# A change to a kernel

A Trainium2 kernel in raw Bass. Each change is traced through the code before it is run; then its result is given, and at the end why.

## The inputs

From the reference program:

~~~python
kernel_name = 'mk_seq_preln_d1_jaxref_r2_e58ca8'
~~~

The reference program's inputs, by name, type and shape:

~~~text
L0_attn_x: float32 [16, 1024, 512]
L0_attn_A_log: float32 [512, 16]
L0_attn_D: float32 [512]
L0_attn_x_proj_w: float32 [96, 512]
L0_attn_dt_proj_w: float32 [512, 64]
L0_attn_dt_proj_b: float32 [512]
L0_ffn_attention_mask: float32 [4, 1, 2048, 2048]
L0_ffn_position_ids: int32 [4, 2048]
L0_ffn_router_w: float32 [512, 1]
L0_ffn_router_b: float32 [1]
L0_ffn_wq: float32 [512, 512]
L0_ffn_wk: float32 [512, 512]
L0_ffn_wv: float32 [512, 512]
L0_ffn_wo: float32 [512, 512]
L0_ffn_w1: float32 [512, 2048]
L0_ffn_w2: float32 [2048, 512]
L0_ffn_ln1: float32 [512]
L0_ffn_ln2: float32 [512]
~~~

## The kernel

This version passes the check below. Parts that the changes do not touch are left out, as marked.

~~~python
from contextlib import ExitStack
import numpy as np
import concourse.bass as bass
from concourse import mybir
ALU = mybir.AluOpType
ACT = mybir.ActivationFunctionType
F32 = mybir.dt.float32
BF16 = mybir.dt.bfloat16
I32 = mybir.dt.int32
U32 = mybir.dt.uint32
AX = mybir.AxisListType
P = 128
EPS = 1e-5
B, L, D, N, R = 16, 1024, 512, 16, 64
CH = 32
NT = P // CH
CHUNKS = D // CH
GROUPS = N // NT
TILES = CHUNKS * GROUPS
# ... lines 20 to 26 stand in the diff
PROJECT = (((10, 0), (10, 0), (10, 1), (10, 1)), ((10, 3), (11, 0), (11, 0), (11, 1)))
COPY_PROJ = ((10, 3), (11, 3))
SUMS1 = {(5, 1): range(0, 2), (5, 2): range(2, 4), (5, 3): range(4, 8), (6, 0): range(8, 10), (6, 1): range(10, 12), (6, 2): range(12, 14), (6, 3): range(14, 17)}
# ... lines 30 to 54 stand in the diff
               x1_dram, w_dram, out, nb_run=B):
    with ExitStack() as ctx:
        def sb(name, shape, dt=F32):
            return ctx.enter_context(nc.sbuf_tensor(name, shape, dt))
        def ps(name, shape, dt=F32):
            return ctx.enter_context(nc.psum_tensor(name, shape, dt))
        def sem(name):
            return semaphores.enter_context(nc.semaphore(name))
        decay = ps("decay", [P, 2, L])
        dx = ps("dx", [P, L])
# ... lines 65 to 73 left out
        a_neg = sb("a_neg", [P, CHUNKS * GROUPS])
        rw = sb("rw", [P, D])
        rb = sb("rb", [P, 1])
        xr = sb("xr", [P, 2, TC, D])
        xh = sb("xh", [P, 2, D])
        xhT = sb("xhT", [P, 3, 2, L])
        xpT = sb("xpT", [P, L])
        te = sb("te", [P, L])
        tu = sb("tu", [P, L])
        delT = sb("delT", [P, KD, L])
        dxT = sb("dxT", [P, KD, L])
        bmat = sb("bmat", [P, GROUPS, L])
        cmat = sb("cmat", [P, GROUPS, L])
        junk = sb("junk", [P, D], BF16)
        wcol = sb("wcol", [P, B * TC])
        wrow = te[:, 0:P]
        eps = sb("eps", [P, 1])
        squares = sb("squares", [P, 2, 2, D], BF16)
        r1 = sb("r1", [P, 9, TC])
        r2 = sb("r2", [P, 9, TC])
        m1 = sb("m1", [P, 3, TC])
        m2 = sb("m2", [P, 3, TC])
        inp = sb("inp", [P, GROUPS, L])
        hid = sb("hid", [P, GROUPS, L])
# ... lines 98 to 107 left out
        b_in = [sem(f"b_in_{g}") for g in range(GROUPS)]
        c_in = [sem(f"c_in_{g}") for g in range(GROUPS)]
        del_rep = [sem("del_rep_even"), sem("del_rep_odd")]
        dx_rep = [sem("dx_rep_even"), sem("dx_rep_odd")]
        repeating = sem("repeating")
        refining = sem("refining")
        a_exp = sem("a_exp")
        a_ready = sem("a_ready")
        dx_ready = sem("dx_ready")
        decay_ready = sem("decay_ready")
        inp_ready = sem("inp_ready")
        hid_ready = sem("hid_ready")
        ch_ready = sem("ch_ready")
        ch_summed = sem("ch_summed")
        ysb_ready = sem("ysb_ready")
        yt_ready = sem("yt_ready")
        y_added = sem("y_added")
# ... lines 125 to 131 stand in the diff
        ln2 = sem("ln2")
        ln2_act = sem("ln2_act")
        xh_ready = sem("xh_ready")
        eps_ready = sem("eps_ready")
        dx_made = [sem(f"dx_made_{k}") for k in range(KD)]
# ... lines 137 to 142 stand in the diff
        NCONST = 9
# ... lines 144 to 150 stand in the diff
            body(0, 0)
            if nb_run > 2:
                with eng.Fori(1, nb_run - 2, 2) as i:
                    body(i, 1)
                    body(i + 1, 0)
            body(nb_run - 1, 1)
        def is_last(b):
            return isinstance(b, int) and b == nb_run - 1
        block = ctx.enter_context(nc.Block())
        @block.sync
        def _(sp):
            HT = TC // 2
            def load_x(b, par, h):
                if has(b, 2):
                    sp.wait_ge(out_done[h], b * 16 - 16)
                sp.dma_start(xr[:, par, h * HT:(h + 1) * HT],
                             x[b].rearrange("(t p) d -> p t d", p=P)[:, h * HT:(h + 1) * HT])\
                    .then_inc(x_in[par][h], 16)
            def store_x1(b, par):
                sp.wait_ge(y_added, b * CHUNKS + CHUNKS)
                sp.dma_start(x1_dram[b].rearrange("(t p) d -> p t d", p=P), xr[:, par]).then_inc(x1_out, 16)
            def store_out(b, par, h):
                sp.wait_ge(out_made, b * TC + (h + 1) * HT)
                sp.dma_start(out[b].rearrange("(t p) d -> p t d", p=P)[:, h * HT:(h + 1) * HT],
                             xr[:, par, h * HT:(h + 1) * HT]).then_inc(out_done[h], 16)
            def repeat(b, c):
                k, r = c // NT, CH * (c % NT)
                if r == 0:
                    sp.wait_ge(dx_made[k], b + 1)
# ... lines 180 to 187 stand in the diff
                    sp.wait_ge(decay_ready, tile(b, c - 1, 0))
                for n in range(NT):
                    sp.dma_start(delr[n * CH:(n + 1) * CH, c % 2], delT[r:r + CH, k]).then_inc(del_rep[c % 2], 16)
            def store_bc(b):
                sp.wait_ge(aux_emptied, b * NUSE + TC + 2)
                sp.sem_inc(repeating, 1)
                if has(b, 1):
                    for s in b_in + c_in:
                        sp.wait_ge(s, b * 16 * NT)
                sp.dma_start(bc_dram, xpT[R:R + 2 * N]).then_inc(bc_out, 16)
            def spread(b, g, which):
                if g == 0 and which == 0:
# ... lines 200 to 207 stand in the diff
                        sp.wait_ge(ch_ready, tile(b - 1, CHUNKS - 1, g) + 1)
                row = which * N + g * NT
                for n in range(NT):
                    sp.dma_start((bmat, cmat)[which][n * CH:(n + 1) * CH, g],
                                 bc_dram[row + n:row + n + 1].to_broadcast([CH, L]))\
                        .then_inc((b_in, c_in)[which][g], 16)
            for h in range(2):
                load_x(0, 0, h)
            for dst, src in ((ident[:], ident_c), (nsum[:], nsum_c), (xproj[:], w_xproj), (dtw[:], w_dt),
                             (dtb[:], dt_b), (dcol[:], D_col), (a_neg[:], A_log), (rw[:], router_w),
                             (rb[:], router_b)):
                sp.dma_start(dst, src).then_inc(consts_in, 16)
            store_bc(0)
            for g in range(GROUPS):
# ... lines 222 to 224 left out
            for g in range(GROUPS):
                spread(0, g, 1)
            def body(b, par):
                final = is_last(b)
                for c in range(CHUNKS):
                    if c < CHUNKS - 2:
                        repeat(b, c + 2)
                    elif not final:
                        repeat(b + 1, c + 2 - CHUNKS)
                    if has(b, 1):
# ... lines 235 to 238 left out
                    if final:
                        continue
# ... lines 241 to 244 left out
                    if c in (14, 15):
                        for g in range(GROUPS):
                            spread(b + 1, g, c - 14)
            batches(sp, body)
            store_x1(nb_run - 1, 1)
            for h in range(2):
                store_out(nb_run - 1, 1, h)
            sp.wait_ge(wrow_ready, 1)
            sp.dma_start(w_dram.rearrange("b (t p) -> (b t) p", p=P)[0:nb_run * TC], wrow[0:nb_run * TC])\
                .then_inc(w_out, 16)
            sp.wait_ge(w_out, 16)
            sp.wait_ge(bc_out, 16 * nb_run)
            sp.wait_ge(x1_out, 16 * nb_run)
            for h in range(2):
                sp.wait_ge(out_done[h], 16 * nb_run)
        @block.tensor
        def _(pe):
            def aux_free(b, key):
                u = USE[key]
                if has(b, 1) or u > 0:
                    pe.wait_ge(aux_emptied, b * NUSE + u)
# ... lines 266 to 272 stand in the diff
                last.then_inc(aux_full, 1)
            def project(b, par, h, ks=range(KD)):
                if 0 in ks:
                    aux_free(b, ("proj", h))
                for k in ks:
                    last = pe.matmul(aux[0:R + 2 * N, :], xproj[:, k, :],
                                     xhT[:, xhat_slot(k, par)[0], xhat_slot(k, par)[1], h * HALF:(h + 1) * HALF],
                                     start=(k == 0), stop=(k == KD - 1))
                if KD - 1 in ks:
# ... lines 282 to 286 left out
            def sum_states(b, par, c, g):
                if g == 0 and (has(b, 1) or c > 0):
                    pe.wait_ge(y_added, b * CHUNKS + c)
                k = c // NT
                if g == 0:
                    i, j = xhat_slot(k, par)
                    for q in range(4):
                        pe.matmul(ps_y[q * CH:(q + 1) * CH, 0:2 * P],
                                  dskip[:, k, c % NT * CH:(c % NT + 1) * CH],
                                  xhT[:, i, j, q * 2 * P:(q + 1) * 2 * P], start=True, stop=False)
                pe.wait_ge(ch_ready, tile(b, c, g) + 1)
                for q in range(4):
                    last = pe.matmul(ps_y[q * CH:(q + 1) * CH, 0:2 * P], nsum[:],
                                     ch[:, g % 2, q * 2 * P:(q + 1) * 2 * P],
                                     start=False, stop=(g == GROUPS - 1))
                last.then_inc(ch_summed, 1)
            def turn_y(b, c):
                pe.wait_ge(ysb_ready, b * CHUNKS + c + 1)
# ... lines 305 to 308 left out
            for t in range(TC):
# ... lines 310 to 316 left out
            def body(b, par):
                final = is_last(b)
                for c in range(CHUNKS):
                    if c > 0:
                        turn_y(b, c - 1)
                    elif has(b, 1):
                        turn_y(b - 1, CHUNKS - 1)
                    for g in range(GROUPS):
                        sum_states(b, par, c, g)
                        for h, at in ((0, (-1, 3)), (1, (0, 0))):
                            if (c, g) == (Z3 + at[0], at[1]):
                                step_size(b, 3, h)
                            for k in range(3):
                                if (c, g) == (Z[k] + at[0], at[1]) and not final:
                                    step_size(b + 1, k, h)
                        if final:
                            continue
                        for t in range(TC):
                            if TURN[t] == (c, g):
                                turn_xhat(b + 1, t)
                        for h in range(2):
                            for k in range(KD):
                                if PROJECT[h][k] == (c, g):
# ... lines 340 to 346 stand in the diff
        def _(act):
            def aux_filled(b, key):
                act.wait_ge(aux_full, b * NUSE + USE[key] + 1)
            def normalise(b, par, t):
                if t == 0:
                    act.wait_ge(ln1, b * LN1 + LN1)
                if t >= 2:
                    act.wait_ge(aux_full, b * NUSE + t - 1)
                elif has(b, 1):
                    act.wait_ge(aux_full, b * NUSE - NUSE + TC - 1 + t)
                nc.scalar.activation(xh[:, t % 2, :], xr[:, par, t, :], ACT.Identity, scale=r1[:, 4, t:t + 1],
                                     bias=r1[:, 6, t:t + 1]).then_inc(xh_ready, 1)
            def copy_xhat(b, par, t):
                aux_filled(b, ("xhat", t))
                if t == 0 and has(b, 1):
                    for k in range(2):
                        act.wait_ge(dx_made[k], b)
                if t == 0 and has(b, 2):
                    for k in range(2, KD):
                        act.wait_ge(dx_made[k], b - 1)
                nc.scalar.activation(xhT[:, 0:2 + par:1 + par, :, t * P:(t + 1) * P],
                                     aux[:].rearrange("p (a k t) -> p a k t", a=2, k=2),
                                     ACT.Copy).then_inc(aux_emptied, 1)
            def copy_proj(b, h):
                aux_filled(b, ("proj", h))
                if has(b, 1) and h == 0:
                    act.wait_ge(bc_out, b * 16)
                nc.scalar.activation(xpT[0:R + 2 * N, h * HALF:(h + 1) * HALF], aux[0:R + 2 * N],
                                     ACT.Copy).then_inc(aux_emptied, 1)
# ... lines 376 to 382 stand in the diff
                            act.wait_ge(s, (b * (CHUNKS // 2) - CHUNKS // 2 + 2 * k + 2) * 16 * NT)
                half = slice(h * HALF, (h + 1) * HALF)
                aux_filled(b, ("z", k, h))
                nc.scalar.activation(te[:, half], aux[:], ACT.Abs, bias=dtb[:, k:k + 1]).then_inc(z_act, 1)
                nc.scalar.activation(dxT[:, k, half], aux[:], ACT.Relu, bias=dtb[:, k:k + 1])\
                    .then_inc(aux_emptied, 1)
            def exp_log(b, k):
# ... lines 390 to 398 stand in the diff
                n = b * LN_ACT
                for i in steps:
                    if i in (8, 9):
                        act.wait_ge(chain_act, n + i)
                    elif has(b, 1) or i >= 2:
                        act.wait_ge(chain_act, n + max(i - 1, 0))
                    if i < 8:
                        nc.scalar.activation(squares[:, norm, i % 2], xr[:, par, i, :], ACT.Identity,
                                             accum_out=m[:, 0, i:i + 1]).then_inc(chain_act, 1)
                    elif i == 8:
                        nc.scalar.activation(m[:, 1, :], m[:, 0, :], ACT.Copy, scale=-1.0 / D).then_inc(chain_act, 1)
                    else:
                        t = i - 9
                        nc.scalar.activation(squares[:, norm, i % 2], xr[:, par, t, :], ACT.Square,
                                             bias=m[:, 1, t:t + 1], accum_out=m[:, 2, t:t + 1])\
                            .then_inc(chain_act, 1)
            def ln1_sums(b, par, steps):
                if 0 in steps:
                    for h in range(2):
                        act.wait_ge(x_in[par][h], (b - par) * 8 + 16)
                    if has(b, 1):
                        act.wait_ge(ln1, b * LN1)
                sums(b, par, steps, 0, m1, ln1_act)
                if 16 in steps:
                    rstd(b, ln1_act, r1, m1)
            def ln2_sums(b, par, steps):
                if 0 in steps:
# ... lines 426 to 432 stand in the diff
            def rstd(b, chain_act, r, m):
                n = b * LN_ACT + 17
                act.wait_ge(chain_act, n)
                nc.scalar.activation(r[:, 0, :], m[:, 2, :], ACT.Identity, scale=1.0 / D, bias=eps[:])\
                    .then_inc(chain_act, 1)
                act.wait_ge(chain_act, n + 1)
                nc.scalar.activation(r[:, 1, :], r[:, 0, :], ACT.Ln).then_inc(chain_act, 1)
                act.wait_ge(chain_act, n + 2)
# ... lines 441 to 448 stand in the diff
            def exp_decay(b, c, g):
                if has(b, 1) or c * GROUPS + g >= 2:
                    act.wait_ge(hid_ready, tile(b, c, g) - 1)
                if g == 0:
                    act.wait_ge(del_rep[c % 2], (b * (CHUNKS // 2) + c // 2 + 1) * 16 * NT)
                i = c * GROUPS + g
                nc.scalar.activation(decay[:, g % 2, :], delr[:, c % 2, :], ACT.Exp, scale=a_neg[:, i:i + 1])\
                    .then_inc(decay_ready, 1)
            def copy_dx(b, c):
                act.wait_ge(dx_rep[c % 2], (b * (CHUNKS // 2) + c // 2 + 1) * 16 * NT)
                if has(b, 1) or c >= 1:
                    act.wait_ge(inp_ready, inputs(b, c, 0))
                nc.scalar.activation(dx[:], dxr[:, c % 2, :], ACT.Copy).then_inc(dx_ready, 1)
            def copy_y(b, c):
                act.wait_ge(ch_summed, tile(b, c, GROUPS - 1) + 1)
                if has(b, 1) or c >= 1:
                    act.wait_ge(yt_ready, b * CHUNKS + c)
# ... lines 466 to 476 left out
            for t in range(TC):
                copy_xhat(0, 0, t)
                if t + 2 < TC:
# ... lines 480 to 490 left out
            def beside(b, par, c, place):
# ... lines 492 to 497 left out
                if has(b, 1):
# ... lines 499 to 502 left out
                    for t in range(TC):
# ... lines 504 to 512 left out
                for t in range(TC):
                    if COPY_XHAT[t] == at:
                        copy_xhat(b + 1, 1 - par, t)
                        if t + 2 < TC:
# ... lines 517 to 520 left out
                if c in Z and place == 1:
                    z_half(b + 1, Z.index(c), 0)
                if c in Z and place == 3:
                    z_half(b + 1, Z.index(c), 1)
                    exp_log(b + 1, Z.index(c))
            def body(b, par):
                final = is_last(b)
                for c in range(CHUNKS):
                    nxt = (b, c + 1) if c < CHUNKS - 1 else (b + 1, 0)
# ... lines 530 to 532 left out
                    elif has(b, 1):
                        copy_y(b - 1, CHUNKS - 1)
                    exp_decay(b, c, 2)
                    exp_decay(b, c, 3)
                    if not (final and c == CHUNKS - 1):
                        copy_dx(*nxt)
                    beside(b, par, c, 1)
                    for g in (0, 1):
                        if not (final and c == CHUNKS - 1):
                            exp_decay(*nxt, g)
                        beside(b, par, c, 2 + g)
            batches(act, body)
            last = nb_run - 1
            copy_y(last, CHUNKS - 1)
            copy_rw(last)
            ln2_sums(last, 1, range(17))
            for t in range(TC):
# ... lines 550 to 574 stand in the diff
                if c == 0:
                    dve.wait_ge(b_in[g], (b + 1) * 16 * NT)
                if has(b, 1) or c > 0:
                    dve.wait_ge(hid_ready, tile(b, c, g) - GROUPS + 1)
# ... lines 579 to 586 stand in the diff
                    dve.wait_ge(ch_ready, tile(b, c, g) - GROUPS + 1)
                nc.vector.tensor_tensor_scan(hid[:, g, :], decay[:, g % 2, :], inp[:, g, :],
                                             0.0, ALU.mult, ALU.add).then_inc(hid_ready, 1)
            def add_y(b, par, c):
                dve.wait_ge(yt_ready, b * CHUNKS + c + 1)
                if c == 0:
                    dve.wait_ge(xh_ready, b * TC + TC)
                x1 = xr[:, par, :, c * CH:(c + 1) * CH].rearrange("p (q t) d -> p t q d", t=2)
                y = ps_y[:, 2 * P:4 * P].rearrange("p (t q d) -> p t q d", t=2, q=4)
                nc.vector.tensor_tensor(x1, x1, y, ALU.add).then_inc(y_added, 1)
# ... lines 597 to 642 stand in the diff
                            elif has(b, 1):
# ... lines 644 to 650 stand in the diff
                            make_input(b + 1, 0, g)
            batches(dve, body)
            last = nb_run - 1
            add_y(last, 1, CHUNKS - 1)
            for h in range(2):
                router(last, 1, h)
            dve.wait_ge(wt_ready, 1)
            nc.vector.tensor_copy(wrow[0:nb_run * TC], aux[0:nb_run * TC, 0:P]).then_inc(wrow_ready, 1)
        @block.gpsimd
        def _(pool):
            def newton(b, m, r, chain, chain_act, per):
# ... lines 662 to 667 left out
                pool.sem_inc(refining, 1)
                nc.gpsimd.tensor_scalar(r[:, 3, :], r[:, 5, :], -0.5, 1.5, ALU.mult, ALU.add).then_inc(chain, 1)
                pool.wait_ge(chain, n + 3)
                nc.gpsimd.tensor_tensor(r[:, 4, :], r[:, 2, :], r[:, 3, :], ALU.mult).then_inc(chain, 1)
                pool.wait_ge(chain, n + 4)
                nc.gpsimd.tensor_tensor(r[:, 6, :], m[:, 1, :], r[:, 4, :], ALU.mult).then_inc(chain, 1)
            def ln1_finish(b):
                if has(b, 1):
                    pool.wait_ge(xh_ready, b * TC)
                newton(b, m1, r1, ln1, ln1_act, LN1)
# ... lines 678 to 700 stand in the diff
                    for g in range(GROUPS):
                        pool.wait_ge(hid_ready, tile(b, c, g) + 1)
                        if c == 0:
                            pool.wait_ge(c_in[g], (b + 1) * 16 * NT)
                        if has(b, 1) or c * GROUPS + g >= 2:
# ... lines 706 to 726 stand in the diff
BM, SM = 4, 2048
LOWEST = -3.0e38
MAGIC = 12582912.0
TWO_PI_HI = 6.28125
TWO_PI_LO = 2 * np.pi - TWO_PI_HI
MLP = {"h2T", "up0", "up1", "up2", "up3", "gT0", "gT1", "gT2", "gT3", "down"}
AHEAD = ("hnT", "v")
BANK_USES = {
    "t0": ["up0", "up2", "GT0", "gT0", "gT2", "hnT", "v"],
# ... lines 736 to 741 left out
def use_number(i, use):
    bank = BANK_OF[use]
    uses = BANK_USES[bank]
    ahead = len(AHEAD) if bank == "t0" else 0
    if isinstance(i, int) and i == -1:
        return AHEAD.index(use)
    if isinstance(i, int) and i == 0:
        return ahead + [u for u in uses if u not in MLP].index(use)
    skipped = sum(u in MLP for u in uses)
    if isinstance(i, int) and i == B:
        return i * len(uses) - skipped + [u for u in uses if u in MLP].index(use)
    return ahead + i * len(uses) - skipped + uses.index(use)
def ffn_phase(nc, semaphores, w_dram, x1_dram, out, mask, pos, wq, wk, wv, wo, w1, w2, ln1, ln2, ident_c, sel16_c, token_c,
              batch_c, inv_c):
    with ExitStack() as ctx:
        def sb(name, shape, dt=F32):
            return ctx.enter_context(nc.sbuf_tensor(name, shape, dt))
        def sem(name):
            return semaphores.enter_context(nc.semaphore(name))
# ... lines 761 to 764 left out
        token = sb("token", [P, TC])
# ... lines 766 to 797 left out
        onehot = sb("onehot", [P, TC, K])
        GT = sb("GT", [P, TC, P])
# ... lines 800 to 848 left out
        def steps(eng, body):
# ... lines 850 to 859 left out
        def final(i):
# ... lines 861 to 872 left out
        def _(sp):
            sp.dma_start(wts[:, 0, :], w_dram).then_inc(wts_in, 16)
            for dst, src in ((ident[:], ident_c), (sel16[:], sel16_c), (token[:], token_c), (batch[:], batch_c),
                             (inv[:], inv_c)):
                sp.dma_start(dst, src).then_inc(loaded, 16)
            for dst, src in ((w_qkv[:, 0], wq), (w_qkv[:, 1], wk), (w_qkv[:, 2], wv), (g1[:], ln1), (w_o[:], wo),
                             (g2[:], ln2), (w_1[:], w1), (w_2[:], w2)):
                sp.dma_start(dst, src).then_inc(loaded, 16)
        @block.gpsimd
        def _(pool):
            def take_index(a, dst, j):
                nc.gpsimd.tensor_copy(dst, cols_i[:, j, bass.ds(a, 1)]).then_inc(idx_copied, 1)
            def gather_x(a, par):
# ... lines 886 to 890 left out
                pool.sem_inc(gathering, 1)
                pool.indirect_dma_start(
                    out=xg[:, par, :], out_offset=None, in_=x1_dram,
                    in_offset=bass.IndirectOffsetOnAxis(ap=idx_x[:, par], axis=0)).then_inc(x_in[par], 16)
            def gather_mask(a, par):
# ... lines 896 to 900 left out
                pool.sem_inc(gathering, 1)
                pool.indirect_dma_start(
                    out=rows_m[:], out_offset=None, in_=mask,
                    in_offset=bass.IndirectOffsetOnAxis(ap=idx_m[:, par], axis=0)).then_inc(m_in, 16)
            def scatter(m, pm):
# ... lines 906 to 908 left out
                pool.sem_inc(scattering, 1)
                pool.indirect_dma_start(
                    out=out, out_offset=bass.IndirectOffsetOnAxis(ap=idx_out[0:KS, pm], axis=0),
                    in_=row[0:KS, pm, :], in_offset=None).then_inc(scattered[pm], 16)
                pool.wait_ge(scattered[pm], (m - pm) * 8 + 16)
            def copied_before(a, which):
                if which == "out":
# ... lines 916 to 919 left out
                at = ("x", "mask").index(which)
# ... lines 921 to 934 left out
            for b in range(B):
                pool.indirect_dma_start(
                    out=pos_i[:, b:b + 1], out_offset=None, in_=pos,
                    in_offset=bass.IndirectOffsetOnAxis(ap=cols_i[:, 1, b:b + 1], axis=0),
                ).then_inc(pos_in, 16)
            steps(pool, body)
        @block.tensor
        def _(pe):
# ... lines 943 to 964 left out
            def values(i, ks=range(KD)):
                if 0 in ks:
                    pe.wait_ge(free["t0"], use_number(i, "hnT") + 1)
                    fill(pe, i, "v")
                for k in ks:
                    last = pe.matmul(one["t0"], hnT[:, k, :], w_qkv[:, 2, k, :], start=(k == 0), stop=(k == KD - 1))
                if KD - 1 in ks:
                    last.then_inc(full["t0"], 1)
# ... lines 973 to 981 left out
            values(-1)
            pe.wait_ge(cols_done, 6)
            def body(i, par):
# ... lines 985 to 997 left out
                if attention(i):
# ... lines 999 to 1010 left out
                    for t in range(TC):
                        last = pe.matmul(one["m0"][:, 0:K], GT[:, t, :], onehot[:, t, :],
                                         start=(t == 0), stop=(t == TC - 1))
# ... lines 1014 to 1031 left out
                if attention(i):
# ... lines 1033 to 1038 left out
                    if not final(i):
# ... lines 1040 to 1042 left out
                if attention(i):
# ... lines 1044 to 1052 left out
                    if not final(i):
                        values(i, range(0, 2))
# ... lines 1055 to 1057 left out
                    if not final(i):
                        values(i, range(2, KD))
# ... lines 1060 to 1062 left out
            steps(pe, body)
        @block.scalar
        def _(act):
            act.wait_ge(loaded, 16 * (SETUP_DMAS + WEIGHT_DMAS))
            for j in range(3):
                for k in range(KD):
                    nc.scalar.activation(w_qkv[:, j, k, :], w_qkv[:, j, k, :], ACT.Copy, scale=g1[:, k:k + 1])\
                        .then_inc(folded, 1)
            for k in range(KD):
                nc.scalar.activation(w_1[:, k, :], w_1[:, k, :], ACT.Copy, scale=g2[:, k:k + 1]).then_inc(folded, 1)
# ... lines 1073 to 1076 left out
            def inverse_root(chain, n, chain_act, na, var, spare, root):
                act.wait_ge(chain, n)
                nc.scalar.activation(spare, var, ACT.Ln).then_inc(chain_act, 1)
                act.wait_ge(chain_act, na + 1)
                nc.scalar.activation(root, spare, ACT.Exp, scale=-0.5).then_inc(chain_act, 1)
# ... lines 1082 to 1104 left out
            def body(i, par):
# ... lines 1106 to 1119 left out
                if attention(i):
# ... lines 1121 to 1123 left out
                    if not final(i):
# ... lines 1125 to 1129 left out
                    if not final(i):
# ... lines 1131 to 1138 left out
            steps(act, body)
        @block.vector
        def _(dve):
# ... lines 1142 to 1156 left out
            for j, scale in enumerate((1.0, 1.0, 2.0)):
                link(V.tensor_scalar(rows_f[:, j, :], rows_f[:, 4, :], scale, batch[:, j:j + 1], ALU.mult, ALU.add))
# ... lines 1159 to 1166 left out
            def newton(sem_, at, r0, v, t, u, r):
# ... lines 1168 to 1171 left out
                V.tensor_scalar(t, u, -0.5, 1.5, ALU.mult, ALU.add).then_inc(sem_, 1)
# ... lines 1173 to 1175 left out
            def prepare(a, par):
# ... lines 1177 to 1186 left out
                V.tensor_tensor(c(3), st[:, 1:2], st[:, 4:5], ALU.add).then_inc(norm, 1)
                V.tensor_tensor(c(4), st[:, 1:2], st[:, 4:5], ALU.subtract).then_inc(norm, 1)
                V.tensor_tensor(c(5), st[:, 2:3], st[:, 5:6], ALU.add).then_inc(norm, 1)
# ... lines 1190 to 1192 left out
                V.tensor_scalar(c(5), c(5), 1.0 / D, EPS, ALU.mult, ALU.add).then_inc(norm, 1)
                dve.wait_ge(norm, at + 7)
                V.scalar_tensor_tensor(c(0), c(6), 0.25, c(5), ALU.mult, ALU.add).then_inc(norm, 1)
                dve.wait_ge(norm_act, a * 5 + 2)
                newton(norm, at + 8, c(2), c(0), c(3), c(4), c(6))
                V.tensor_scalar(xn[:, par, :], xg[:, par, :], c(1), c(6), ALU.subtract, ALU.mult).then_inc(norm, 1)
                dve.wait_ge(norm_act, a * 5 + 3)
                V.tensor_scalar(c(9), c(8), 1.0 / D, 1e-6, ALU.mult, ALU.add).then_inc(norm, 1)
# ... lines 1201 to 1204 left out
            def make_base(a, par):
                if not (isinstance(a, int) and a <= 1):
                    dve.wait_ge(row_ready, a - 1)
                V.scalar_tensor_tensor(base[:, par, :], xn[:, par, :], notsel[:, bass.ds(a, 1)], xg[:, par, :],
                                       ALU.mult, ALU.add).then_inc(based, 1)
# ... lines 1210 to 1224 left out
            angle_step(V.tensor_tensor(ang[:, 2], pos_f[:].unsqueeze(2).to_broadcast(f3),
                                       inv[:].unsqueeze(1).to_broadcast(f3), ALU.mult))
            angle_step(V.tensor_scalar(ang[:, 3], ang[:, 2], float(1 / (2 * np.pi)), MAGIC, ALU.mult, ALU.add))
            angle_step(V.tensor_scalar(ang[:, 1], ang[:, 3], MAGIC, None, ALU.subtract))
            angle_step(V.scalar_tensor_tensor(ang[:, 3], ang[:, 1], -TWO_PI_HI, ang[:, 2], ALU.mult, ALU.add))
            angle_step(V.scalar_tensor_tensor(ang[:, 2], ang[:, 1], -TWO_PI_LO, ang[:, 3], ALU.mult, ALU.add))
            angle_step(V.tensor_scalar(ang[:, 0], ang[:, 2], 3.1415925, -3.1415925, ALU.min, ALU.max))
            angle_step(V.scalar_tensor_tensor(ang[:, 3], ang[:, 0], -1.0, ang[:, 0], ALU.mult, ALU.max))
            angle_step(V.tensor_scalar(ang[:, 1], ang[:, 3], -1.0, float(np.pi / 2), ALU.mult, ALU.add))
            assert n[0] == ANGLE
            dve.wait_ge(angle, ANGLE + 2)
            def one_hot(a):
                if not (isinstance(a, int) and a == 0):
                    dve.wait_ge(full["m0"], use_number(a - 1, "mask") + 1)
                V.tensor_tensor(onehot[:], idx_bc[:, bass.ds(a, 1), :].to_broadcast([P, TC, K]),
                                token[:].unsqueeze(2).to_broadcast([P, TC, K]), ALU.is_equal)\
                 .then_inc(onehot_ready, 1)
            def rotate(i, j):
# ... lines 1243 to 1248 left out
                c = cos[:, bass.ds(i, 1), :].to_broadcast(s3)
                s = sin[:, bass.ds(i, 1), :].to_broadcast(s3)
# ... lines 1251 to 1259 left out
                V.tensor_tensor(y[:, :, 0, :], y[:, :, 0, :], r[:, :, 0, :], ALU.subtract).then_inc(rope, 1)
                V.tensor_tensor(y[:, :, 1, :], y[:, :, 1, :], r[:, :, 1, :], ALU.add).then_inc(rope, 1)
            def body(i, par):
                a, m, pm = i, i - 1, 1 - par
                if attention(i):
                    for j, use in enumerate(("q", "k")):
                        rotate(i, j)
                        dve.wait_ge(rope, i * ROPE + 6 * j + 4)
                        dve.sem_inc(free[BANK_OF[use]], 1)
# ... lines 1269 to 1284 left out
                    V.scalar_tensor_tensor(p3, s3, float(1 / np.sqrt(np.float32(HD))),
                                           msel[:, 0:KS].unsqueeze(1).to_broadcast([P, H, KS]), ALU.mult, ALU.add)\
# ... lines 1287 to 1290 left out
                    V.tensor_tensor(p3, p3, mx[:, 0, :].unsqueeze(2).to_broadcast([P, H, KS]), ALU.subtract)\
                     .then_inc(soft, 1)
                    if not final(i):
                        prepare(i + 1, pm)
                if attention(i):
# ... lines 1296 to 1301 left out
                    V.tensor_reduce(mx[:, 1, :], prob[:, :, 0:KS], AX.X, ALU.add).then_inc(soft, 1)
# ... lines 1303 to 1306 left out
                    V.tensor_tensor(osb[:].rearrange("p (k j e) -> p k j e", k=4, j=4),
                                    one[bank].rearrange("p (k j e) -> p k j e", k=4, j=4),
                                    mx[:, 2, :].rearrange("p (j k) -> p k j", j=4).unsqueeze(3)
                                    .to_broadcast([P, 4, 4, HD]), ALU.mult).then_inc(o_ready, 1)
                    dve.wait_ge(o_ready, a * 2 + 2)
                    dve.sem_inc(free[bank], 1)
                if mlp(i):
                    bank = filled(dve, i, "down")
                    V.tensor_tensor(x1f[:, pm, :], one[bank], x1f[:, pm, :], ALU.add).then_inc(free[bank], 1)
# ... lines 1316 to 1319 left out
                    V.scalar_tensor_tensor(row[:, pm, :], x1f[:, pm, :], wsel[:, bass.ds(m, 1)], base[:, pm, :],
                                           ALU.mult, ALU.add).then_inc(row_ready, 1)
                if attention(i):
                    if not final(i):
# ... lines 1324 to 1327 left out
                    V.tensor_tensor(x1f[:, par, :], one[bank], xn[:, par, :], ALU.add).then_inc(norm2, 1)
                    dve.wait_ge(norm2, n2 + 1)
                    dve.sem_inc(free[bank], 1)
                    dve.wait_ge(norm2_act, a * 3 + 1)
                    V.tensor_scalar(v[:, 17:18], v[:, 16:17], 1.0 / D, 1e-6, ALU.mult, ALU.add).then_inc(norm2, 1)
# ... lines 1333 to 1335 left out
            steps(dve, body)
# ... lines 1337 to 1343 left out
def layernorm_scan_and_chosen_tokens(nc, a, out, x1_dram, w_dram, bc_dram):
    with ExitStack() as semaphores:
        scan_phase(nc, semaphores, a["x"], a["A_log"], a["w_xproj"], a["w_dt"], a["dt_b"], a["D_col"],
                   a["router_w"], a["router_b"], a["ident"], a["state_sum"], bc_dram, x1_dram, w_dram, out)
        ffn_phase(nc, semaphores, w_dram, x1_dram.rearrange("b l d -> (b l) d"), out.rearrange("b l d -> (b l) d"),
                  a["mask"], a["pos"], a["wq"], a["wk"], a["wv"], a["wo"], a["w1"], a["w2"], a["ln1"], a["ln2"],
                  a["ident"], a["batch_rows"], a["token"], a["batch_first"], a["inv_freq"])
def shape_constants(np):
# ... lines 1352 to 1357 left out
    return {
# ... lines 1359 to 1361 left out
        "token": (m[:, None] + P * np.arange(TC)[None]).astype(np.float32),
# ... lines 1363 to 1365 left out
def kernel(**inputs):
# ... lines 1367 to 1373 left out
    arrays = {
        "x": i["L0_attn_x"],
        "A_log": i["L0_attn_A_log"].reshape(CHUNKS, CH, GROUPS, NT).transpose(3, 1, 0, 2).reshape(P, TILES),
# ... lines 1377 to 1385 left out
        "ln2": i["L0_ffn_ln2"].reshape(KD, P).T,
# ... lines 1387 to 1401 left out
~~~

## The check

Each version is built for the chip and then run in the instruction-level simulator with its race detector on. The run must end, and the outputs must be finite and agree with the reference within bounds. A version can fail by a data race, a semaphore race, a deadlock, NaN or inf, wrong values, a read of memory that it has not written, or a refusal by the build. The simulator fills memory that was never written with NaN and refuses most reads of bytes that still belong to an earlier tile.

## Change 1, to the kernel above

~~~diff
--- before.py
+++ after.py
@@ -20,7 +20,6 @@
 TC = L // P
 KD = D // P
 HALF = 512
-SOFTPLUS_AFTER = 2
 YADD = 1
 TURN = ((7, 1), (7, 2), (8, 0), (8, 1), (8, 2), (9, 0), (9, 1), (9, 2))
 COPY_XHAT = ((7, 3), (8, 1), (8, 2), (8, 3), (9, 1), (9, 2), (9, 3), (10, 1))
@@ -30,25 +29,28 @@
 SUMS2 = {(0, 1): range(0, 2), (0, 2): range(2, 4), (0, 3): range(4, 8), (1, 0): range(8, 10), (1, 1): range(10, 12), (1, 2): range(12, 14), (1, 3): range(14, 17)}
 MAKE_OUT = ((3, 1), (3, 1), (3, 2), (3, 2), (3, 3), (3, 3), (3, 3), (3, 3))
 NORM1 = 7
-Z = (12, 13, 14)
+Z = (12, 13, 15)
 Z3 = 1
-SOFTPLUS_NEXT = {13: ((0, 0), (0, 1)), 14: ((0, 2), (1, 0)), 15: ((1, 1),)}
-SOFTPLUS_NOW = {0: ((2, 0),), 2: ((2, 1),), 4: ((3, 0),), 6: ((3, 1),)}
-MULTIPLY_DX = {(1, 0): 1, (3, 0): 2, (8, 0): 3}
+DELTA = {(13, 0): (1, 0, 0), (13, 2): (1, 0, 1), (14, 0): (1, 0, 2), (14, 2): (1, 0, 3),
+         (14, 3): (1, 1, 0), (15, 1): (1, 1, 1), (15, 3): (1, 1, 2), (0, 1): (0, 1, 3),
+         (0, 3): (0, 2, 0), (1, 1): (0, 2, 1), (1, 3): (0, 2, 2), (2, 3): (0, 2, 3),
+         (2, 2): (0, 3, 0), (3, 0): (0, 3, 1), (4, 0): (0, 3, 2), (5, 0): (0, 3, 3)}
 RW_COPY = (2, 0)
 ROUTER = (2, 3)
 FINISH1 = (7, 0)
 FINISH2 = (2, 1)
 OWN = GROUPS - 1
+OWN_AT = tuple(range(1, 15))
+ROUTED = (4, 2)
 STORE_LOAD = (3, 4)
 USES = [("xhat", t) for t in range(TC)] + [("proj", 0), ("proj", 1)] + [("z", k, h) for k in range(KD) for h in range(2)]
 USE = {key: u for u, key in enumerate(USES)}
 NUSE = len(USES)
 LN1 = 5
-LN2 = 6
+LN2 = 7
 LN_ACT = 20
 ZSTEPS = 3
-ZACT = 5
+ZACT = 6
 def xhat_slot(k, par):
     return (0, k) if k < 2 else (1 + par, k - 2)
 def scan_phase(nc, semaphores, x, A_log, w_xproj, w_dt, dt_b, D_col, router_w, router_b, ident_c, nsum_c, bc_dram,
@@ -125,7 +127,10 @@
         aux_full = sem("aux_full")
         aux_emptied = sem("aux_emptied")
         z_act = sem("z_act")
-        z_dve = sem("z_dve")
+        exp_added = sem("exp_added")
+        rest_added = sem("rest_added")
+        relu_added = sem("relu_added")
+        stepping = sem("stepping")
         rw_ready = sem("rw_ready")
         ln1 = sem("ln1")
         ln1_act = sem("ln1_act")
@@ -137,6 +142,7 @@
         pool_input = sem("pool_input")
         dskip_ready = sem("dskip_ready")
         router_sum = sem("router_sum")
+        wcol_ready = sem("wcol_ready")
         out_made = sem("out_made")
         wt_ready = sem("wt_ready")
         wrow_ready = sem("wrow_ready")
@@ -144,7 +150,9 @@
         def tile(b, c, g):
             return b * TILES + c * GROUPS + g
         def inputs(b, c, g):
-            return b * CHUNKS * OWN + c * OWN + g
+            return b * (TILES - len(OWN_AT)) + c * GROUPS + g - sum(p < c for p in OWN_AT)
+        def pool_inputs(b, c):
+            return b * len(OWN_AT) + sum(p <= c for p in OWN_AT)
         def has(b, least):
             return not isinstance(b, int) or b >= least
         def batches(eng, body):
@@ -180,8 +188,12 @@
                     sp.sem_inc(repeating, 1)
                 if has(b, 1) or c >= 2:
                     sp.wait_ge(dx_ready, b * CHUNKS + c - 1)
-                    sp.sem_inc(repeating, 1)
-                    sp.wait_ge(pool_input, b * CHUNKS + c - 1)
+                    if c >= 2 and c - 2 in OWN_AT:
+                        sp.sem_inc(repeating, 1)
+                        sp.wait_ge(pool_input, pool_inputs(b, c - 2))
+                    elif c < 2 and c - 2 + CHUNKS in OWN_AT:
+                        sp.sem_inc(repeating, 1)
+                        sp.wait_ge(pool_input, pool_inputs(b - 1, c - 2 + CHUNKS))
                 for n in range(NT):
                     sp.dma_start(dxr[n * CH:(n + 1) * CH, c % 2], dxT[r:r + CH, k]).then_inc(dx_rep[c % 2], 16)
                 if has(b, 1) or c >= 2:
@@ -200,8 +212,8 @@
                     sp.wait_ge(bc_out, b * 16 + 16)
                     sp.sem_inc(repeating, 1)
                 if has(b, 1):
-                    if which == 0 and g == OWN:
-                        sp.wait_ge(pool_input, b * CHUNKS)
+                    if which == 0 and g == OWN and CHUNKS - 1 in OWN_AT:
+                        sp.wait_ge(pool_input, pool_inputs(b - 1, CHUNKS - 1))
                     elif which == 0:
                         sp.wait_ge(inp_ready, inputs(b - 1, CHUNKS - 1, g) + 1)
                     else:
@@ -266,7 +278,7 @@
             def turn_xhat(b, t):
                 aux_free(b, ("xhat", t))
                 if t == 0 and has(b, 2):
-                    pe.wait_ge(router_sum, b * 10 - 10)
+                    pe.wait_ge(router_sum, b * TC - TC)
                 pe.wait_ge(xh_ready, b * TC + t + 1)
                 for k in range(KD):
                     last = pe.transpose(aux[:, k * P:(k + 1) * P], xh[:, t % 2, k * P:(k + 1) * P], ident[:])
@@ -340,7 +352,7 @@
                                     project(b + 1, 1 - par, h, (k,))
             batches(pe, body)
             turn_y(nb_run - 1, CHUNKS - 1)
-            pe.wait_ge(router_sum, 10 * nb_run)
+            pe.wait_ge(wcol_ready, nb_run)
             pe.wait_ge(aux_emptied, nb_run * NUSE)
             pe.transpose(aux[0:nb_run * TC, 0:P], wcol[:, 0:nb_run * TC], ident[:]).then_inc(wt_ready, 1)
         @block.scalar
@@ -376,7 +388,7 @@
             def z_half(b, k, h):
                 if h == 0:
                     if has(b, 1) or k > 0:
-                        act.wait_ge(z_dve, b * KD * ZSTEPS + ZSTEPS * (k - 1) + 2)
+                        act.wait_ge(exp_added, (b * KD + k) * 16)
                         act.wait_ge(z_act, b * KD * ZACT + k * ZACT)
                     if has(b, 1):
                         for s in dx_rep + del_rep:
@@ -390,9 +402,13 @@
                 n = b * KD * ZACT + k * ZACT
                 act.wait_ge(z_act, n + 2)
                 nc.scalar.activation(te[:], te[:], ACT.Exp, scale=-1.0).then_inc(z_act, 1)
+                if has(b, 1) or k > 0:
+                    act.wait_ge(rest_added, (b * KD + k) * 16)
                 act.wait_ge(z_act, n + 3)
                 nc.scalar.activation(tu[:], te[:], ACT.Identity, bias=1.0).then_inc(z_act, 1)
                 nc.scalar.activation(delT[:, k, :], te[:], ACT.Ln, bias=1.0).then_inc(z_act, 1)
+                act.wait_ge(z_act, n + 4)
+                nc.scalar.activation(tu[:], tu[:], ACT.Identity, scale=-1.0, bias=1.0).then_inc(z_act, 1)
             def copy_rw(b):
                 nc.scalar.activation(aux[:], rw[:], ACT.Copy).then_inc(rw_ready, 1)
             def sums(b, par, steps, norm, m, chain_act):
@@ -426,7 +442,7 @@
                     act.wait_ge(y_added, b * CHUNKS + CHUNKS)
                     if has(b, 1):
                         act.wait_ge(ln2, b * LN2)
-                        act.wait_ge(router_sum, b * 10)
+                        act.wait_ge(router_sum, b * TC)
                 sums(b, par, steps, 1, m2, ln2_act)
                 if 16 in steps:
                     rstd(b, ln2_act, r2, m2)
@@ -441,8 +457,8 @@
                 nc.scalar.activation(r[:, 2, :], r[:, 1, :], ACT.Exp, scale=-0.5).then_inc(chain_act, 1)
             def make_out(b, par, t):
                 if t % 4 == 0:
-                    act.wait_ge(ln2, b * LN2 + LN2)
-                    act.wait_ge(router_sum, b * 10 + t + 4)
+                    act.wait_ge(ln2, b * LN2 + LN2 - 1)
+                    act.wait_ge(router_sum, b * TC + t + 4)
                     act.wait_ge(x1_out, b * 16 + 16)
                 nc.scalar.activation(xr[:, par, t, :], xr[:, par, t, :], ACT.Identity, scale=r2[:, 7, t:t + 1],
                                      bias=r2[:, 6, t:t + 1]).then_inc(out_made, 1)
@@ -550,25 +566,6 @@
                 make_out(last, 1, t)
         @block.vector
         def _(dve):
-            def softplus(b, par, k, step):
-                na = b * KD * ZACT + ZACT * k
-                n = b * KD * ZSTEPS + ZSTEPS * k
-                if step == 0:
-                    dve.wait_ge(z_act, na + 4)
-                    nc.vector.scalar_tensor_tensor(tu[:], tu[:], 1.0, te[:], ALU.subtract, ALU.subtract)\
-                        .then_inc(z_dve, 1)
-                    dve.wait_ge(z_act, na + 5)
-                    dve.wait_ge(z_dve, n + 1)
-                    nc.vector.tensor_tensor(delT[:, k, :], delT[:, k, :], tu[:], ALU.subtract).then_inc(z_dve, 1)
-                elif step == 1:
-                    dve.wait_ge(aux_emptied, b * NUSE + USE[("z", k, 1)] + 1)
-                    dve.wait_ge(z_dve, n + 2)
-                    nc.vector.tensor_tensor(delT[:, k, :], delT[:, k, :], dxT[:, k, :], ALU.add).then_inc(z_dve, 1)
-                else:
-                    dve.wait_ge(z_dve, n + 3)
-                    i, j = xhat_slot(k, par)
-                    nc.vector.tensor_tensor(dxT[:, k, :], delT[:, k, :], xhT[:, i, j, :], ALU.mult)\
-                        .then_inc(dx_made[k], 1)
             def make_input(b, c, g):
                 if g == 0:
                     dve.wait_ge(dx_ready, b * CHUNKS + c + 1)
@@ -579,8 +576,8 @@
                 nc.vector.tensor_tensor(inp[:, g, :], dx[:], bmat[:, g, :], ALU.mult).then_inc(inp_ready, 1)
             def scan(b, c, g):
                 dve.wait_ge(decay_ready, tile(b, c, g) + 1)
-                if g == OWN:
-                    dve.wait_ge(pool_input, b * CHUNKS + c + 1)
+                if g == OWN and c in OWN_AT:
+                    dve.wait_ge(pool_input, pool_inputs(b, c))
                 else:
                     dve.wait_ge(inp_ready, inputs(b, c, g) + 1)
                 if has(b, 1) or c > 0:
@@ -597,46 +594,28 @@
             def router(b, par, h):
                 if h == 0:
                     dve.wait_ge(rw_ready, b + 1)
+                    if has(b, 1):
+                        dve.wait_ge(wcol_ready, b)
                     dve.wait_ge(ln2_act, b * LN_ACT + 9)
                 for t in range(4 * h, 4 * h + 4):
                     if has(b, 1) or t > 0:
-                        dve.wait_ge(router_sum, b * 10 + t)
+                        dve.wait_ge(router_sum, b * TC + t)
                     nc.vector.scalar_tensor_tensor(junk[:], xr[:, par, t, :], m2[:, 1, t:t + 1], aux[:],
                                                    ALU.add, ALU.mult, accum_out=r2[:, 8, t:t + 1])\
                         .then_inc(router_sum, 1)
-                if h == 0:
-                    return
-                dve.wait_ge(router_sum, b * 10 + TC)
-                dve.wait_ge(ln2, b * LN2 + LN2)
-                nc.vector.tensor_tensor(r2[:, 3, :], r2[:, 8, :], r2[:, 4, :], ALU.mult).then_inc(router_sum, 1)
-                dve.wait_ge(router_sum, b * 10 + TC + 1)
-                nc.vector.tensor_scalar(wcol[:, bass.ds(b * TC, TC)], r2[:, 3, :], rb[:, 0:1], None, ALU.add)\
-                    .then_inc(router_sum, 1)
             nc.vector.memset(eps[:], EPS).then_inc(eps_ready, 1)
             dve.wait_ge(consts_in, 16 * NCONST)
             for k in range(KD):
                 nc.vector.tensor_scalar(dskip[:, k, :], ident[:], dcol[:, k:k + 1], None, ALU.mult)\
                     .then_inc(dskip_ready, 1)
-            for k in range(3):
-                if k == 2:
-                    for g in range(OWN):
-                        make_input(0, 0, g)
-                for step in range(3):
-                    if k not in MULTIPLY_DX.values() or step < 2:
-                        if all((k, step) not in steps for steps in SOFTPLUS_NOW.values()):
-                            softplus(0, 0, k, step)
+            for g in range(GROUPS):
+                make_input(0, 0, g)
             def body(b, par):
                 final = is_last(b)
                 other = 1 - par
                 for c in range(CHUNKS):
                     for g in range(GROUPS):
                         scan(b, c, g)
-                        if g == SOFTPLUS_AFTER:
-                            for k, step in SOFTPLUS_NOW.get(c, ()):
-                                softplus(b, par, k, step)
-                            for k, step in SOFTPLUS_NEXT.get(c, ()):
-                                if not final:
-                                    softplus(b + 1, other, k, step)
                         if g == YADD:
                             if c >= 1:
                                 add_y(b, par, c - 1)
@@ -644,7 +623,9 @@
                                 add_y(b - 1, other, CHUNKS - 1)
                     if has(b, 1) and c in ROUTER:
                         router(b - 1, other, ROUTER.index(c))
-                    for g in range(OWN):
+                    for g in range(GROUPS):
+                        if g == OWN and (c + 1) % CHUNKS in OWN_AT:
+                            continue
                         if c < CHUNKS - 1:
                             make_input(b, c + 1, g)
                         elif not final:
@@ -678,23 +659,42 @@
             def ln2_finish(b):
                 if has(b, 1):
                     pool.wait_ge(out_made, b * TC)
-                    pool.wait_ge(router_sum, b * 10)
                 newton(b, m2, r2, ln2, ln2_act, LN2)
                 pool.sem_inc(refining, 1)
                 nc.gpsimd.tensor_scalar(r2[:, 7, :], r2[:, 4, :], 1.0, None, ALU.add).then_inc(ln2, 1)
+            def route(b):
+                pool.wait_ge(router_sum, b * TC + TC)
+                nc.gpsimd.tensor_tensor(r2[:, 3, :], r2[:, 8, :], r2[:, 4, :], ALU.mult).then_inc(ln2, 1)
+                pool.wait_ge(ln2, b * LN2 + LN2)
+                pool.sem_inc(refining, 1)
+                nc.gpsimd.tensor_tensor(wcol[:, bass.ds(b * TC, TC)], r2[:, 3, :], rb[:].to_broadcast([P, TC]),
+                                        ALU.add).then_inc(wcol_ready, 1)
             def make_input(b, c):
                 pool.wait_ge(dx_rep[c % 2], (b * (CHUNKS // 2) + c // 2 + 1) * 16 * NT)
-                if c == 0:
-                    pool.wait_ge(b_in[OWN], (b + 1) * 16 * NT)
-                if has(b, 1) or c > 0:
-                    pool.wait_ge(hid_ready, tile(b, c, 0))
+                pool.wait_ge(hid_ready, tile(b, c, 0))
                 nc.gpsimd.tensor_tensor(inp[:, OWN, :], dxr[:, c % 2, :], bmat[:, OWN, :], ALU.mult)\
                     .then_inc(pool_input, 1)
-            def multiply_dx(b, par, k):
-                pool.wait_ge(z_dve, b * KD * ZSTEPS + ZSTEPS * k + 3)
-                i, j = xhat_slot(k, par)
-                nc.gpsimd.tensor_tensor(dxT[:, k, :], delT[:, k, :], xhT[:, i, j, :], ALU.mult)\
-                    .then_inc(dx_made[k], 1)
+            def delta(b, par, k, step):
+                n = (b * KD + k + 1) * 16
+                if step == 0:
+                    pool.wait_ge(z_act, b * KD * ZACT + k * ZACT + ZACT)
+                    pool.sem_inc(stepping, 1)
+                    pool.dma_start(delT[:, k, :], te[:], accum_op=ALU.add).then_inc(exp_added, 16)
+                elif step == 1:
+                    pool.wait_ge(exp_added, n)
+                    pool.sem_inc(stepping, 1)
+                    pool.dma_start(delT[:, k, :], tu[:], accum_op=ALU.add).then_inc(rest_added, 16)
+                elif step == 2:
+                    pool.wait_ge(aux_emptied, b * NUSE + USE[("z", k, 1)] + 1)
+                    pool.sem_inc(stepping, 1)
+                    pool.wait_ge(rest_added, n)
+                    pool.sem_inc(stepping, 1)
+                    pool.dma_start(delT[:, k, :], dxT[:, k, :], accum_op=ALU.add).then_inc(relu_added, 16)
+                else:
+                    pool.wait_ge(relu_added, n)
+                    i, j = xhat_slot(k, par)
+                    nc.gpsimd.tensor_tensor(dxT[:, k, :], delT[:, k, :], xhT[:, i, j, :], ALU.mult)\
+                        .then_inc(dx_made[k], 1)
             def body(b, par):
                 final = is_last(b)
                 for c in range(CHUNKS):
@@ -706,21 +706,27 @@
                             pool.wait_ge(ch_summed, tile(b, c, g) - 1)
                         nc.gpsimd.tensor_tensor(ch[:, g % 2, :], hid[:, g, :], cmat[:, g, :],
                                                 ALU.mult).then_inc(ch_ready, 1)
-                        k = MULTIPLY_DX.get((c, g))
-                        if k is not None:
-                            multiply_dx(b, par, k)
+                        if (c, g) in DELTA:
+                            ahead, k, step = DELTA[c, g]
+                            if not ahead:
+                                delta(b, par, k, step)
+                            elif not final:
+                                delta(b + 1, 1 - par, k, step)
                         if (c, g) == FINISH1 and not final:
                             ln1_finish(b + 1)
                         if (c, g) == FINISH2 and has(b, 1):
                             ln2_finish(b - 1)
-                    if c < CHUNKS - 1:
+                        if (c, g) == ROUTED and has(b, 1):
+                            route(b - 1)
+                    if c + 1 in OWN_AT:
                         make_input(b, c + 1)
-                    elif not final:
-                        make_input(b + 1, 0)
             ln1_finish(0)
-            make_input(0, 0)
+            for k, steps in ((0, 4), (1, 3)):
+                for step in range(steps):
+                    delta(0, 0, k, step)
             batches(pool, body)
             ln2_finish(nb_run - 1)
+            route(nb_run - 1)
 K = 128
 KS = K - 1
 H, HD, F = 16, 32, 2048
~~~

### Trace

1. Hunks in order.
 - Constants: `Z` moves k=2 to chunk 15. `DELTA` replaces the SOFTPLUS and MULTIPLY tables. `OWN_AT`=1..14, `ROUTED`=(4,2), LN2=7, ZACT=6.
 - Semaphores: `z_dve` goes; `exp_added`, `rest_added`, `relu_added`, `stepping` and `wcol_ready` come. `inputs` and `pool_inputs` recount.
 - SP: waits of `repeat` and `spread`. PE: `router_sum` counts and the final wait.
 - ACT: waits on te and tu, plus a sixth z_act op. DVE: softplus removed, group 3 inputs at chunks 0 and 15, router tail removed.
 - Pool: `route`, and `delta` with three accumulating DMAs onto `delT`.

2. Counts. `inputs(b,c,g)` is 50b+4c+g minus the own chunks below c. Chunk 0 gives 0..3, chunk 1 gives 4..6, chunk 2 starts at 7, and chunk 15 gives 46..49. DVE skips g=3 when (c+1)%16 is in 1..14, so it issues 4+14*3+4=50. Pool issues for c+1 in 1..14, which is 14, matching `pool_inputs`.

3. inp[3] between two writers. The chunk 1 Pool write waits `hid_ready` ≥ tile(b,1,0), so scan (0,3) has read DVE's value. The chunk 15 DVE write waits tile(b,15,3)-3, so scan (14,3) is complete, and that scan waited for `pool_input`. Pool's dropped `b_in[OWN]` wait: DVE's `make_input(b,0,3)` waits it, and `hid_ready` carries it to Pool.

4. dxr and bmat reuse. `repeat(b,c)` waits `dx_ready` for chunk c-2, and Pool's read when c-2 is in 1..14. For c=0 that is chunk 14 of b-1, value 14b. For c=1 it is chunk 15, which Pool never reads. `spread` for B, g=3, waits `inputs(b-1,15,3)+1`=50b; DVE's last input follows scan (14,3), which waited for Pool's last read. dx itself: `copy_dx` waits `inputs(b,c,0)`, which includes DVE's group 3 reads.

5. z_act. Per k: two Abs, Exp (3), tu (4), Ln (5), 1-tu (6), agreeing with ZACT=6. `act.wait_ge(z_act, n + 4)` precedes the in-place tu op. Step 0 waits n+6, so te, tu and delT are all complete. The sum ln(1+e)+e+(1-u) equals the old expression up to fp32 rounding. For tiny e, u=1 leaves e intact.

6. Are the accumulates onto delT ordered? The Trainium skill's DMA page says an accumulate reads its destination and writes later, and that only the completion semaphore orders two of them. Step 1 waits `exp_added` n, step 2 waits `rest_added` n, and step 3 waits `relu_added` n, each the full multiple of 16. Each semaphore has one DMA in flight: the next step 0 needs ACT's next te, and ACT waits `exp_added` (b*KD+k)*16 first. The accumulates are issued from GpSimd, the queue that page requires for them.

7. Overwrites. te is rewritten by `z_half` after `exp_added` of k-1, and tu after `rest_added` of k-1. dxT is read by step 2 after `aux_emptied` of z(k,1), then overwritten by step 3 after `relu_added`. The next batch's Relu and Ln wait for dx_rep and del_rep at 2k+2 copies each, which follow `dx_made[k]`. The final `wrow` alias of te is written after `wt_ready`, which comes after `wcol_ready` on Pool, past every `exp_added` wait.

8. DELTA order in a body: (0,1) k1 step 3; (0,3),(1,1),(1,3),(2,3) k2 steps 0..3; (2,2),(3,0),(4,0),(5,0) k3 steps 0..3; (13,0),(13,2),(14,0),(14,2) next k0; (14,3),(15,1),(15,3) next k1 steps 0..2. The dictionary's odd listing of (2,3) before (2,2) has no effect. The prologue runs k0 fully and k1 steps 0..2, which matches what body 0 expects.

9. Deadlock at chunk 13? PE at (13,0) waits for z(1,0) to be emptied. ACT's `z_half(b+1,1,0)` waits `exp_added` of k0, from Pool (13,0). That needs hid (13,0), ch_summed (12,2) and ACT's chunk 12 work, all earlier. ACT's `exp_log` k1 at place 3 waits Pool (13,2), whose multiply needs ch_summed (13,0), issued before PE's step_size. No cycle.

10. Chunks 14 and 15. SP at c=14 waits `dx_made[0]` from Pool (14,2); chunk 15's data was sent at SP c=13. ACT at c=15 place 1 needs Pool (14,3), and place 3 needs Pool (15,1), which needs ch_summed (14,3). PE at (15,0) has already summed group 0 when it waits. For k3 at chunk 1, ACT waits Pool (0,3) and (1,1); both are reachable before PE's (1,0) step_size wait blocks anything they need. `dx_made[1]` at (0,1) precedes SP's chunk 4 repeat; k2 by (2,3) serves chunk 8, and k3 by (5,0) serves chunk 12.

11. The ACT prologue lines are left out, so its k=0..2 calls cannot be read. The old DVE prologue used k 0..2, and nothing printed contradicts that.

12. Router. ln2 per batch: newton 5, r2[7] is 6, and the first route op is 7. `make_out` waits LN2-1=6, so it does not need route. Route(b-1) at (4,2) waits for 8 router ops finished by DVE in chunk 3. ACT's `ln2_sums(b)` waits 7b, reached in the previous body. DVE's next router waits `wcol_ready` ≥ b before rewriting r2[8]. PE waits `wcol_ready` nb_run before transposing, and aux reuse waits (b-1)*8.

13. ln2_finish lost its router wait. Does newton(b) overwrite r2[3] while route(b-1) reads it? Both run on Pool. Later Pool multiplies' ch_ready, returned through ch_summed, stand between them. In route, `ln2` ≥ b*7+7 guards the r2[3] read. rb is broadcast along the free axis in SBUF, and its load reaches Pool through DVE's consts_in wait and hid_ready.

14. Forecast: no fault follows from the printed lines. The riskiest access is the second accumulate onto delT, closed by `pool.wait_ge(exp_added, n)`. Residual risk lies in the unseen ACT prologue and the cross-engine wait chain around chunk 13. A pass is expected.

Verdict before the run: it passes the check (chance of passing: 82 in 100).

### Result

The version passed the check. It also gave the right result on a Trainium2 chip.

## Why change 1 passed

A near version failed with a semaphore race:

~~~text
SemaphoreRace: Pool (I-9231) waits for semaphore $138 delta_step >= 144, which can be met by Pool (I-9211) (incremented it to 144) and also by Pool (I-9226) (incremented it to 160): on hardware the wait may pass after either.
~~~

From that version to this one (the hunks that bear on the fault; 2 others are left out):

~~~diff
--- before.py
+++ after.py
@@ -128,5 +128,7 @@
         aux_emptied = sem("aux_emptied")
         z_act = sem("z_act")
-        delta_step = sem("delta_step")
+        exp_added = sem("exp_added")
+        rest_added = sem("rest_added")
+        relu_added = sem("relu_added")
         stepping = sem("stepping")
         rw_ready = sem("rw_ready")
@@ -674,21 +676,21 @@
                     .then_inc(pool_input, 1)
             def delta(b, par, k, step):
-                n = (b * KD * 3 + k * 3) * 16
+                n = (b * KD + k + 1) * 16
                 if step == 0:
                     pool.wait_ge(z_act, b * KD * ZACT + k * ZACT + ZACT)
                     pool.sem_inc(stepping, 1)
-                    pool.dma_start(delT[:, k, :], te[:], accum_op=ALU.add).then_inc(delta_step, 16)
+                    pool.dma_start(delT[:, k, :], te[:], accum_op=ALU.add).then_inc(exp_added, 16)
                 elif step == 1:
-                    pool.wait_ge(delta_step, n + 16)
+                    pool.wait_ge(exp_added, n)
                     pool.sem_inc(stepping, 1)
-                    pool.dma_start(delT[:, k, :], tu[:], accum_op=ALU.add).then_inc(delta_step, 16)
+                    pool.dma_start(delT[:, k, :], tu[:], accum_op=ALU.add).then_inc(rest_added, 16)
                 elif step == 2:
                     pool.wait_ge(aux_emptied, b * NUSE + USE[("z", k, 1)] + 1)
                     pool.sem_inc(stepping, 1)
-                    pool.wait_ge(delta_step, n + 32)
+                    pool.wait_ge(rest_added, n)
                     pool.sem_inc(stepping, 1)
-                    pool.dma_start(delT[:, k, :], dxT[:, k, :], accum_op=ALU.add).then_inc(delta_step, 16)
+                    pool.dma_start(delT[:, k, :], dxT[:, k, :], accum_op=ALU.add).then_inc(relu_added, 16)
                 else:
-                    pool.wait_ge(delta_step, n + 48)
+                    pool.wait_ge(relu_added, n)
                     i, j = xhat_slot(k, par)
                     nc.gpsimd.tensor_tensor(dxT[:, k, :], delT[:, k, :], xhT[:, i, j, :], ALU.mult)\
~~~

The tightest place is the `DELTA` interleaving: `(2, 2): (0, 3, 0)` runs before `(2, 3): (0, 2, 3)`. Pool therefore issues the first accumulate of k=3 while the third accumulate of k=2, issued at (1,3), has not yet been waited for. They touch different `delT[:, k, :]` slices and read `te` and `dxT[:, 2, :]`, so only the semaphore is at stake.

In the near version both count on `delta_step`. For b=0, k=2, n is 96, and step 3 waits for n+48 = 144. I-9211 raises it to 144 and I-9226 to 160, which fit k=2 step 2 and k=3 step 0; the pairing is inferred from these values. The Trainium skill's DMA page states the rule: with two DMAs in flight on one semaphore, the later one's early engine completions can fill the earlier one's count. The k=2 multiply could then read a half-updated `delT`; no chip run of the near version is shown.

Here step 3 waits `pool.wait_ge(relu_added, n)`, n=48, while k=3 step 0 increments `exp_added`. The next `relu_added` DMA is issued at (4,0), after that wait. `exp_added` for k=2 was already awaited by step 1 at (1,1). This version passed the check and gave the right result on the chip.

The trace in hindsight. Step 6 decided it: "Each semaphore has one DMA in flight". It gave the reason for `exp_added` alone and did not test `relu_added` across the interleaving.

Step 8 is false where it gives the "order in a body" as "(2,3) k2 steps 0..3; (2,2)": (2,2), k=3 step 0, runs first, which is the overlap behind the near failure.

Step 11 is false in "The old DVE prologue used k 0..2": its filters skipped every k=2 step, leaving softplus for k=0 and 1; k=2 only issued `make_input`. That step also rested on the left-out ACT prologue; the pass settles that doubt for these runs, as it does the chunk 13 wait cycle of step 9.

To carry over. When a change moves work onto DMAs with a step schedule, sort the schedule by run order and check that no semaphore on which a wait takes the count of a first DMA alone has a second DMA that is ordered neither after that wait nor after the completion of its first; give such overlapping steps separate semaphores.
